# Batch-norm attention kernel: single-bank late images, full-precision apply for the last two, two-stage batch statistics, finer first store

A Trainium2 kernel in raw Bass, reviewed for correctness before it was run.

## The reference

~~~python
import numpy as np
import jax
import jax.numpy as jnp
def _softmax(x, axis=-1):
    return jax.nn.softmax(x, axis=axis)
def _gelu(x):
    return jax.nn.gelu(x, approximate=True)
def _silu(x):
    return jax.nn.silu(x)
def _sigmoid(x):
    return jax.nn.sigmoid(x)
def _layernorm(x, axis=-1, eps=1e-05):
    m = jnp.mean(x, axis=axis, keepdims=True)
    v = jnp.var(x, axis=axis, keepdims=True)
    return (x - m) / jnp.sqrt(v + eps)
def _scatter_add(tgt, idx, src, axis=0):
    return tgt.at[idx].add(src)
def _segment_sum(src, seg, n):
    return jax.ops.segment_sum(src, seg, n)
kernel_name = 'mk_conv_seq_d1_conv_nchw512_r4_563306'
def setup_inputs(seed: int=0):
    np.random.seed(seed)
    _w = jnp.asarray
    def _rec_inputs():
        import jax
        import jax.numpy as jnp
        _gk = jax.random.key(seed)
        x = -0.000125 + 0.9999 * jax.random.normal(jax.random.fold_in(_gk, 1), (16, 128, 16, 16), jnp.float32)
        return x
    x = _rec_inputs()
    def _L0_conv_setup():
        import jax, jax.numpy as jnp
        import numpy as np
        B, C, H, W, HEADS = (16, 128, 16, 16, 8)
        EPS = 1e-05
        key = jax.random.key(seed)
        ks = jax.random.split(key, 5)
        s = C ** (-0.5)
        return {'x': jax.random.normal(ks[0], (B, C, H, W), dtype=jnp.float32), 'Wq': jax.random.normal(ks[1], (C, C), dtype=jnp.float32) * s, 'Wk': jax.random.normal(ks[2], (C, C), dtype=jnp.float32) * s, 'Wv': jax.random.normal(ks[3], (C, C), dtype=jnp.float32) * s, 'Wo': jax.random.normal(ks[4], (C, C), dtype=jnp.float32) * s, 'gamma': jnp.ones((C,), dtype=jnp.float32), 'beta': jnp.zeros((C,), dtype=jnp.float32)}
    _L0_conv_all = _L0_conv_setup()
    _L0_conv_in = {k: v for k, v in _L0_conv_all.items() if k in ('Wq', 'Wk', 'Wv', 'Wo', 'gamma', 'beta')}
    del _L0_conv_all
    return {'x': x, 'L0_conv_Wq': _L0_conv_in['Wq'], 'L0_conv_Wk': _L0_conv_in['Wk'], 'L0_conv_Wv': _L0_conv_in['Wv'], 'L0_conv_Wo': _L0_conv_in['Wo'], 'L0_conv_gamma': _L0_conv_in['gamma'], 'L0_conv_beta': _L0_conv_in['beta']}
def reference(x, L0_conv_Wq, L0_conv_Wk, L0_conv_Wv, L0_conv_Wo, L0_conv_gamma, L0_conv_beta):
    import jax
    import jax.numpy as jnp
    def _L0_conv_ref(x, Wq, Wk, Wv, Wo, gamma, beta):
        import jax, jax.numpy as jnp
        import numpy as np
        B, C, H, W, HEADS = (16, 128, 16, 16, 8)
        EPS = 1e-05
        Bb, Cc, Hh, Ww = x.shape
        d = Cc // HEADS
        n = Hh * Ww
        def proj(Wt):
            return jnp.einsum('oc,bchw->bohw', Wt, x).reshape(Bb, HEADS, d, n)
        q = proj(Wq)
        k = proj(Wk)
        v = proj(Wv)
        k = jax.nn.softmax(k, axis=-2)
        context = jnp.einsum('bhdn,bhen->bhde', k, v)
        out = jnp.einsum('bhdn,bhde->bhen', q, context)
        out = out.reshape(Bb, Cc, Hh, Ww)
        out = jnp.einsum('oc,bchw->bohw', Wo, out)
        y = out + x
        mean = jnp.mean(y, axis=(0, 2, 3), keepdims=True)
        var = jnp.var(y, axis=(0, 2, 3), keepdims=True)
        yn = (y - mean) * jax.lax.rsqrt(var + EPS)
        return yn * gamma[None, :, None, None] + beta[None, :, None, None]
    def _gn(v, G=32, eps=1e-05):
        B_, C_, H_, W_ = v.shape
        g = v.reshape(B_, G, C_ // G, H_, W_)
        m = jnp.mean(g, axis=(2, 3, 4), keepdims=True)
        s = jnp.var(g, axis=(2, 3, 4), keepdims=True)
        return ((g - m) / jnp.sqrt(s + eps)).reshape(v.shape)
    def _ln_c(v, eps=1e-06):
        m = jnp.mean(v, axis=1, keepdims=True)
        s = jnp.var(v, axis=1, keepdims=True)
        return (v - m) / jnp.sqrt(s + eps)
    def _ln_t(v, eps=1e-05):
        m = jnp.mean(v, axis=-1, keepdims=True)
        s = jnp.var(v, axis=-1, keepdims=True)
        return (v - m) / jnp.sqrt(s + eps)
    def _to_tokens(v):
        B_, C_, H_, W_ = v.shape
        return v.reshape(B_, C_, H_ * W_).transpose(0, 2, 1)
    def _from_tokens(t, like):
        B_, C_, H_, W_ = like.shape
        return t.transpose(0, 2, 1).reshape(B_, C_, H_, W_)
    x = _L0_conv_ref(x, L0_conv_Wq, L0_conv_Wk, L0_conv_Wv, L0_conv_Wo, L0_conv_gamma, L0_conv_beta)
    return x
_drawn_inputs = setup_inputs
def setup_inputs(seed=0):
    import zlib
    import numpy as np
    out = dict(_drawn_inputs(seed))
    spreads = {'L0_conv_gamma': (1.0, 0.2), 'L0_conv_beta': (0.0, 0.1)}
    factors = {}
    for name, (base, spread) in spreads.items():
        noise = np.random.default_rng([zlib.crc32(name.encode()), seed]).standard_normal(out[name].shape)
        drawn = base * np.exp(spread * noise) if base else spread * noise
        out[name] = jnp.asarray(drawn.astype(out[name].dtype))
    for name, factor in factors.items():
        out[name] = (out[name] * factor).astype(out[name].dtype)
    return out
~~~

## The kernel before

This version passed the check below.

~~~python
from contextlib import ExitStack
import concourse.bass as bass
from concourse import mybir
ALU = mybir.AluOpType
ACT = mybir.ActivationFunctionType
AX = mybir.AxisListType
F32 = mybir.dt.float32
F32R = mybir.dt.float32r
BF16 = mybir.dt.bfloat16
B = 16
C = 128
N = 256
HEADS = 8
D = C // HEADS
CH = N // 128
T = 64
PAIRS = B // 2
GROUP = 4
EPS = 1e-5
LO_BY_VECTOR = 4
IN_PSUM = 8
WARM_UP = 7
X_PIECES = [(0, 1), (1, 2), (2, 4), (4, 6), (6, 8), (8, 10), (10, 12), (12, 14), (14, 16)]
STORES = [
    (0, 2, "vector"),
    (8, 10, "scalar"),
    (2, 4, "vector"),
    (4, 6, "vector"),
    (10, 12, "scalar"),
    (6, 8, "vector"),
    (12, 14, "vector"),
    (14, 16, "scalar"),
]
def attention_batchnorm(nc: bass.Bass, x, w, affine, out):
    with ExitStack() as ctx:
        def sb(name, shape, dt=F32):
            return ctx.enter_context(nc.sbuf_tensor(name, shape, dt))
        def sem(name):
            return ctx.enter_context(nc.semaphore(name))
        w_sb = sb("w_sb", [C, 4 * C])
        wkv = w_sb[:, 0:2 * C]
        wq = w_sb[:, 2 * C:3 * C]
        woT = w_sb[:, 3 * C:4 * C]
        wkv_hi = sb("wkv_hi", [C, 2 * C], F32R)
        wkv_lo = sb("wkv_lo", [C, 2 * C], F32R)
        same_head = sb("same_head", [C, C])
        identity = sb("identity", [C, GROUP, C], BF16)
        gamma_beta = sb("gamma_beta", [C, 2])
        x_sb = sb("x_sb", [C, B, N])
        y_sb = sb("y_sb", [C, B, N])
        x_hi = sb("x_hi", [C, B, N], F32R)
        x_lo = sb("x_lo", [C, B, N], F32R)
        k_max = sb("k_max", [128, B, CH, HEADS])
        probs = sb("probs", [128, B, CH, C])
        k_sum = sb("k_sum", [128, B, CH * HEADS])
        k_inv = sb("k_inv", [128, B, CH * HEADS])
        v_sb = sb("v_sb", [128, B, CH, C])
        ct_sb = sb("ct_sb", [C, B, C])
        u_sb = sb("u_sb", [C, B, C])
        a_hi = sb("a_hi", [C, B, C], F32R)
        a_lo = sb("a_lo", [C, B, C], F32R)
        stats = sb("stats", [C, PAIRS + 1, 6])
        mean_var = sb("mean_var", [C, 2])
        eps = sb("eps", [C, 1])
        std = sb("std", [C, 1])
        rstd = sb("rstd", [C, 1])
        mean_gamma = sb("mean_gamma", [C, 1])
        scale = sb("scale", [C, 1])
        shift = sb("shift", [C, 1])
        banks = ctx.enter_context(nc.psum_tensor("banks", [128, 8, 512], F32))
        def kv_bank(image):
            return (4, 6, 0, 2, 0, 2, 0, 2)[image // 2] + image % 2
        def kv_ps(lo, hi):
            return banks[:, kv_bank(lo):kv_bank(lo) + hi - lo, :].rearrange("n i (g c) -> n i g c", g=CH)
        def ct_ps(lo, hi):
            return banks[:, 4, 0:(hi - lo) * T].rearrange("e (b d) -> e b d", d=T)
        def u_ps(lo, hi):
            return banks[:, 5, 0:(hi - lo) * C].rearrange("d (b o) -> d b o", o=C)
        def a_ps(lo, hi):
            return banks[:, 6, 0:(hi - lo) * C].rearrange("c (b o) -> c b o", o=C)
        def y_ps(lo, hi):
            if lo >= B - 2:
                return banks[:, lo - B + 5:hi - B + 5, 0:N]
            bank = 7 if lo < IN_PSUM else (lo - IN_PSUM) // 2
            return banks[:, bank, lo % 2 * N:(lo % 2 + hi - lo) * N].rearrange("c (b n) -> c b n", n=N)
        wkv_landed = sem("wkv_landed")
        wqo_landed = sem("wqo_landed")
        affine_landed = sem("affine_landed")
        x_landed = [sem(f"x_landed{i}") for i in range(len(X_PIECES))]
        mask_step = sem("mask_step")
        consts_ready = sem("consts_ready")
        w_hi_ready = sem("w_hi_ready")
        w_lo_ready = sem("w_lo_ready")
        x_hi_ready = sem("x_hi_ready")
        x_lo_ready = sem("x_lo_ready")
        first_lo_ready = sem("first_lo_ready")
        kv_ready = sem("kv_ready")
        max_ready = sem("max_ready")
        shift_ready = sem("shift_ready")
        exp_ready = sem("exp_ready")
        sum_ready = sem("sum_ready")
        inv_ready = sem("inv_ready")
        probs_ready = sem("probs_ready")
        v_ready = sem("v_ready")
        ct_ready = sem("ct_ready")
        ct_masked = sem("ct_masked")
        u_ready = sem("u_ready")
        u_copied = sem("u_copied")
        a_ready = sem("a_ready")
        a_hi_ready = sem("a_hi_ready")
        a_lo_ready = sem("a_lo_ready")
        y_ready = sem("y_ready")
        y_copied = sem("y_copied")
        y_counted = sem("y_counted")
        aggregated = sem("aggregated")
        rstd_ready = sem("rstd_ready")
        mean_gamma_ready = sem("mean_gamma_ready")
        affine_ready = sem("affine_ready")
        std_ready = sem("std_ready")
        out_by_vector = sem("out_by_vector")
        out_by_scalar = sem("out_by_scalar")
        stored = sem("stored")
        def in_memory(t, lo, hi):
            if hi - lo == 1:
                return t[lo // 2, :, lo % 2 * N:(lo % 2 + 1) * N]
            return t[lo // 2:hi // 2].rearrange("p c n -> c p n")
        def on_chip(t, lo, hi):
            if hi - lo == 1:
                return t[:, lo, :]
            return t[:, lo:hi, :].rearrange("c (p i) n -> c p (i n)", i=2)
        def outputs(maker, instruction, done):
            for lo, hi, engine in STORES:
                if engine == maker:
                    source = y_sb[:, lo:hi, :] if lo < IN_PSUM else y_ps(lo, hi)
                    instruction(y_sb[:, lo:hi, :], source).then_inc(done, 1)
        block = ctx.enter_context(nc.Block())
        @block.sync
        def _(sp):
            def load(i):
                lo, hi = X_PIECES[i]
                sp.dma_start(on_chip(x_sb, lo, hi), in_memory(x, lo, hi)).then_inc(x_landed[i], 16)
            sp.dma_start(wkv, w[:, 0:2 * C]).then_inc(wkv_landed, 16)
            load(0)
            load(1)
            load(2)
            load(3)
            load(4)
            load(5)
            sp.dma_start(w_sb[:, 2 * C:4 * C], w[:, 2 * C:4 * C]).then_inc(wqo_landed, 16)
            load(6)
            load(7)
            load(8)
            sp.dma_start(gamma_beta[:, :], affine).then_inc(affine_landed, 16)
            vector_steps = scalar_steps = 0
            for lo, hi, maker in STORES:
                if maker == "vector":
                    vector_steps += 1
                    sp.wait_ge(out_by_vector, vector_steps)
                else:
                    scalar_steps += 1
                    sp.wait_ge(out_by_scalar, scalar_steps)
                sp.dma_start(in_memory(out, lo, hi), on_chip(y_sb, lo, hi)).then_inc(stored, 16)
            sp.wait_ge(stored, 16 * len(STORES))
        @block.gpsimd
        def _(pool):
            def split_lo(lo, hi):
                pool.wait_ge(x_hi_ready, hi)
                nc.gpsimd.tensor_tensor(x_lo[:, lo:hi, :], x_sb[:, lo:hi, :], x_hi[:, lo:hi, :].bitcast(F32),
                                        ALU.subtract).then_inc(x_lo_ready, hi - lo)
            def normalise(lo, hi):
                pool.wait_ge(inv_ready, hi)
                inv = k_inv[:, lo:hi, :].rearrange("n i (g o) -> n (i g) o", o=1)
                heads = probs[:, lo:hi].rearrange("n i g (h d) -> n (i g h) d", d=D)
                nc.gpsimd.tensor_tensor(heads, heads, inv.to_broadcast([128, (hi - lo) * CH * HEADS, D]),
                                        ALU.mult).then_inc(probs_ready, hi - lo)
            nc.gpsimd.memset(same_head[:, :], 1.0).then_inc(mask_step, 1)
            nc.gpsimd.memset(identity[:, :, :], 0.0).then_inc(mask_step, 1)
            pool.wait_ge(mask_step, 2)
            blocks = same_head[:, :].rearrange("p (h d) -> p h d", d=D)
            nc.gpsimd.affine_select(out=blocks, in_=blocks, compare_op=ALU.is_ge, fill=0.0, base=0,
                                    pattern=[[-D, HEADS], [0, D]], channel_multiplier=1).then_inc(mask_step, 1)
            pool.wait_ge(mask_step, 3)
            nc.gpsimd.affine_select(out=blocks, in_=blocks, compare_op=ALU.is_ge, fill=0.0, base=D - 1,
                                    pattern=[[D, HEADS], [0, D]], channel_multiplier=-1).then_inc(consts_ready, 1)
            nc.gpsimd.affine_select(out=identity[:, :, :], in_=identity[:, :, :], compare_op=ALU.not_equal,
                                    fill=1.0, base=0, pattern=[[0, GROUP], [-1, C]],
                                    channel_multiplier=1).then_inc(consts_ready, 1)
            split_lo(4, 6)
            normalise(0, 2)
            split_lo(6, 8)
            split_lo(8, 10)
            normalise(2, 4)
            split_lo(10, 12)
            split_lo(12, 14)
            normalise(4, 6)
            normalise(6, 8)
            split_lo(14, 16)
            normalise(8, 10)
            normalise(10, 12)
            normalise(12, 14)
            normalise(14, 16)
        @block.scalar
        def _(act):
            def split_hi(lo, hi):
                act.wait_ge(x_landed[X_PIECES.index((lo, hi))], 16)
                nc.scalar.activation(x_hi[:, lo:hi, :], x_sb[:, lo:hi, :], ACT.Copy).then_inc(x_hi_ready, hi - lo)
            def exponentials(lo, hi):
                act.wait_ge(shift_ready, hi)
                nc.scalar.activation(probs[:, lo:hi], probs[:, lo:hi], ACT.Exp).then_inc(exp_ready, hi - lo)
            def copy_values(lo, hi):
                act.wait_ge(shift_ready, hi)
                nc.scalar.activation(v_sb[:, lo:hi], kv_ps(lo, hi)[:, :, :, C:2 * C],
                                     ACT.Copy).then_inc(v_ready, hi - lo)
            def copy_u(lo, hi):
                act.wait_ge(u_ready, hi)
                nc.scalar.activation(u_sb[:, lo:hi, :], u_ps(lo, hi), ACT.Copy).then_inc(u_copied, hi - lo)
            def split_a_hi(lo, hi):
                act.wait_ge(a_ready, hi)
                nc.scalar.activation(a_hi[:, lo:hi, :], a_ps(lo, hi), ACT.Copy).then_inc(a_hi_ready, hi - lo)
            def copy_y(lo, hi):
                act.wait_ge(y_ready, hi)
                nc.scalar.activation(y_sb[:, lo:hi, :], y_ps(lo, hi), ACT.Copy).then_inc(y_copied, hi - lo)
            split_hi(0, 1)
            split_hi(1, 2)
            split_hi(2, 4)
            exponentials(0, 1)
            split_hi(4, 6)
            exponentials(1, 2)
            copy_values(0, 1)
            split_hi(6, 8)
            copy_values(1, 2)
            split_hi(8, 10)
            copy_values(2, 4)
            exponentials(2, 4)
            copy_values(4, 6)
            exponentials(4, 6)
            split_hi(10, 12)
            split_hi(12, 14)
            copy_u(0, 2)
            copy_values(6, 8)
            exponentials(6, 8)
            split_hi(14, 16)
            split_a_hi(0, 2)
            copy_values(8, 10)
            exponentials(8, 10)
            copy_y(0, 2)
            copy_u(2, 4)
            exponentials(10, 12)
            copy_values(10, 12)
            split_a_hi(2, 4)
            copy_u(4, 8)
            exponentials(12, 14)
            split_a_hi(4, 8)
            copy_y(2, 4)
            copy_values(12, 14)
            exponentials(14, 16)
            copy_u(8, 12)
            copy_y(4, 6)
            copy_values(14, 16)
            split_a_hi(8, 12)
            copy_y(6, 8)
            copy_u(12, 14)
            split_a_hi(12, 14)
            copy_u(14, 16)
            split_a_hi(14, 16)
            act.wait_ge(aggregated, 1)
            nc.scalar.activation(std[:, :], mean_var[:, 1:2], ACT.Sqrt, bias=eps[:, 0:1]).then_inc(std_ready, 1)
            act.wait_ge(affine_ready, 2)
            outputs("scalar", lambda to, of: nc.scalar.activation(to, of, ACT.Identity, bias=shift[:, 0:1],
                                                                  scale=scale[:, 0:1]), out_by_scalar)
        @block.vector
        def _(dve):
            def split_lo(lo, hi):
                dve.wait_ge(x_hi_ready, hi)
                nc.vector.tensor_tensor(x_lo[:, lo:hi, :], x_sb[:, lo:hi, :], x_hi[:, lo:hi, :].bitcast(F32),
                                        ALU.subtract).then_inc(first_lo_ready, hi - lo)
            def keys(lo, hi):
                return kv_ps(lo, hi)[:, :, :, 0:C].rearrange("n i g (h d) -> n (i g) h d", d=D)
            def largest_keys(lo, hi):
                dve.wait_ge(kv_ready, hi)
                nc.vector.tensor_reduce(k_max[:, lo:hi].rearrange("n i g h -> n (i g) h"), keys(lo, hi), AX.X,
                                        ALU.max).then_inc(max_ready, hi - lo)
            def shift_keys(lo, hi):
                dve.wait_ge(max_ready, hi)
                largest = k_max[:, lo:hi].rearrange("n i g (h o) -> n (i g) h o", o=1)
                nc.vector.tensor_tensor(probs[:, lo:hi].rearrange("n i g (h d) -> n (i g) h d", d=D), keys(lo, hi),
                                        largest.to_broadcast([128, (hi - lo) * CH, HEADS, D]),
                                        ALU.subtract).then_inc(shift_ready, hi - lo)
            def sum_heads(lo, hi):
                dve.wait_ge(exp_ready, hi)
                nc.vector.tensor_reduce(k_sum[:, lo:hi, :], probs[:, lo:hi].rearrange("n i g (h d) -> n (i g h) d", d=D),
                                        AX.X, ALU.add).then_inc(sum_ready, hi - lo)
            def invert_sums(lo, hi):
                dve.wait_ge(sum_ready, hi)
                nc.vector.reciprocal(k_inv[:, lo:hi, :], k_sum[:, lo:hi, :]).then_inc(inv_ready, hi - lo)
            def mask_context(lo, hi):
                dve.wait_ge(ct_ready, hi)
                if lo == 0:
                    dve.wait_ge(consts_ready, 2)
                mask = same_head[:, :].rearrange("e (o t d) -> e o t d", o=1, t=2).to_broadcast([C, hi - lo, 2, T])
                both = ct_ps(lo, hi).rearrange("e b (o d) -> e b o d", o=1).to_broadcast([C, hi - lo, 2, T])
                nc.vector.tensor_tensor(ct_sb[:, lo:hi, :].rearrange("e b (t d) -> e b t d", t=2), both, mask,
                                        ALU.mult).then_inc(ct_masked, hi - lo)
            def split_a_lo(lo, hi):
                dve.wait_ge(a_hi_ready, hi)
                nc.vector.tensor_tensor(a_lo[:, lo:hi, :], a_ps(lo, hi), a_hi[:, lo:hi, :].bitcast(F32),
                                        ALU.subtract).then_inc(a_lo_ready, hi - lo)
            def count_y(lo, hi):
                if lo < IN_PSUM:
                    dve.wait_ge(y_copied, hi)
                    y = y_sb[:, lo:hi, :]
                else:
                    dve.wait_ge(y_ready, hi)
                    y = y_ps(lo, hi)
                place = lo // 2 + (lo == B - 1)
                nc.vector.bn_stats(stats[:, place, :], y.rearrange("c b n -> c (b n)")).then_inc(y_counted, 1)
            nc.vector.memset(eps[:, :], EPS)
            dve.wait_ge(wkv_landed, 16)
            nc.vector.tensor_copy(wkv_hi[:, :], wkv).then_inc(w_hi_ready, 1)
            dve.wait_ge(w_hi_ready, 1)
            nc.vector.tensor_tensor(wkv_lo[:, :], wkv, wkv_hi[:, :].bitcast(F32), ALU.subtract).then_inc(w_lo_ready, 1)
            split_lo(0, 1)
            split_lo(1, 2)
            largest_keys(0, 1)
            shift_keys(0, 1)
            largest_keys(1, 2)
            shift_keys(1, 2)
            split_lo(2, 4)
            sum_heads(0, 2)
            invert_sums(0, 2)
            largest_keys(2, 4)
            shift_keys(2, 4)
            largest_keys(4, 6)
            shift_keys(4, 6)
            sum_heads(2, 4)
            mask_context(0, 2)
            invert_sums(2, 4)
            largest_keys(6, 8)
            sum_heads(4, 6)
            shift_keys(6, 8)
            largest_keys(8, 10)
            invert_sums(4, 6)
            shift_keys(8, 10)
            mask_context(2, 4)
            sum_heads(6, 8)
            split_a_lo(0, 2)
            invert_sums(6, 8)
            largest_keys(10, 12)
            sum_heads(8, 10)
            shift_keys(10, 12)
            count_y(0, 2)
            invert_sums(8, 10)
            sum_heads(10, 12)
            mask_context(4, 8)
            invert_sums(10, 12)
            largest_keys(12, 14)
            shift_keys(12, 14)
            largest_keys(14, 16)
            split_a_lo(2, 4)
            shift_keys(14, 16)
            sum_heads(12, 14)
            mask_context(8, 12)
            invert_sums(12, 14)
            split_a_lo(4, 8)
            count_y(2, 4)
            sum_heads(14, 16)
            invert_sums(14, 16)
            count_y(4, 6)
            mask_context(12, 14)
            split_a_lo(8, 12)
            count_y(6, 8)
            mask_context(14, 16)
            split_a_lo(12, 14)
            count_y(8, 10)
            count_y(10, 12)
            split_a_lo(14, 16)
            count_y(12, 14)
            count_y(14, 15)
            count_y(15, 16)
            dve.wait_ge(y_counted, PAIRS + 1)
            nc.vector.bn_aggr(mean_var[:, :], stats[:, :, :].rearrange("c p s -> c (p s)")).then_inc(aggregated, 1)
            dve.wait_ge(aggregated, 1)
            dve.wait_ge(affine_landed, 16)
            nc.vector.tensor_tensor(mean_gamma[:, :], mean_var[:, 0:1], gamma_beta[:, 0:1],
                                    ALU.mult).then_inc(mean_gamma_ready, 1)
            dve.wait_ge(std_ready, 1)
            nc.vector.reciprocal(rstd[:, :], std[:, :]).then_inc(rstd_ready, 1)
            dve.wait_ge(rstd_ready, 1)
            nc.vector.tensor_tensor(scale[:, :], rstd[:, :], gamma_beta[:, 0:1], ALU.mult).then_inc(affine_ready, 1)
            dve.wait_ge(mean_gamma_ready, 1)
            nc.vector.scalar_tensor_tensor(out=shift[:, :], in0=mean_gamma[:, :], scalar=rstd[:, 0:1],
                                           in1=gamma_beta[:, 1:2], op0=ALU.mult, op1=ALU.subtract,
                                           reverse1=True).then_inc(affine_ready, 1)
            dve.wait_ge(affine_ready, 2)
            outputs("vector", lambda to, of: nc.vector.tensor_scalar(to, of, scale[:, 0:1], shift[:, 0:1],
                                                                     ALU.mult, ALU.add), out_by_vector)
        @block.tensor
        def _(pe):
            def project(lo, hi):
                if lo == 0:
                    pe.wait_ge(w_hi_ready, 1)
                pe.wait_ge(x_hi_ready, hi)
                if lo >= 8:
                    pe.wait_ge(v_ready, hi - 4)
                def pass_over(image, xs, ws, start, stop):
                    for g in range(CH):
                        last = nc.tensor.matmul(kv_ps(image, image + 1)[:, 0, g, :], xs[:, image, g * 128:(g + 1) * 128],
                                                ws[:, :], start=start and g == 0, stop=stop, skip_group_check=True)
                    return last
                for image in range(lo, hi):
                    pass_over(image, x_hi, wkv_hi, True, False)
                if lo == 0:
                    pe.wait_ge(w_lo_ready, 1)
                for image in range(lo, hi):
                    pass_over(image, x_hi, wkv_lo, False, False)
                if lo < LO_BY_VECTOR:
                    pe.wait_ge(first_lo_ready, hi)
                else:
                    pe.wait_ge(x_lo_ready, hi - LO_BY_VECTOR)
                for image in range(lo, hi):
                    pass_over(image, x_lo, wkv_hi, False, True).then_inc(kv_ready, 1)
            def context(lo, hi):
                pe.wait_ge(probs_ready, hi)
                pe.wait_ge(v_ready, hi)
                if lo > 0:
                    pe.wait_ge(ct_masked, lo)
                for image in range(lo, hi):
                    ct = ct_ps(lo, hi)[:, image - lo, :]
                    for g in range(CH):
                        for t in range(0, C, T):
                            last = nc.tensor.matmul(ct[t:t + T, :], v_sb[:, image, g, t:t + T],
                                                    probs[:, image, g, t:t + T], start=(g == 0), stop=(g == CH - 1),
                                                    tile_position=(0, t), skip_group_check=True)
                last.then_inc(ct_ready, hi - lo)
            def times_wo(lo, hi):
                if lo == 0:
                    pe.wait_ge(wqo_landed, 16)
                pe.wait_ge(ct_masked, hi)
                if lo > 0:
                    pe.wait_ge(u_copied, lo)
                for image in range(lo, hi):
                    last = nc.tensor.matmul(u_ps(lo, hi)[:, image - lo, :], ct_sb[:, image, :], woT, start=True,
                                            stop=True, skip_group_check=True)
                last.then_inc(u_ready, hi - lo)
            def times_wq(lo, hi):
                a = a_ps(lo, hi).rearrange("c b o -> c (b o)")
                if lo == 0:
                    pe.wait_ge(v_ready, 4)
                    pe.wait_ge(consts_ready, 2)
                else:
                    pe.wait_ge(a_lo_ready, lo)
                nc.tensor.matmul(a, identity[:, 0, :], identity[:, 0:hi - lo, :].rearrange("c b o -> c (b o)"),
                                 start=True, stop=False)
                pe.wait_ge(u_copied, hi)
                nc.tensor.matmul(a, wq, u_sb[:, lo:hi, :].rearrange("d b o -> d (b o)"), start=False,
                                 stop=True).then_inc(a_ready, hi - lo)
            def apply(lo, hi):
                pe.wait_ge(a_hi_ready, hi)
                if lo >= IN_PSUM:
                    pe.wait_ge(v_ready, 14 if lo < 12 else 16)
                elif lo > 0:
                    pe.wait_ge(y_copied, lo)
                else:
                    pe.wait_ge(v_ready, 4)
                def pass_over(a, xs, start, stop):
                    for image in range(lo, hi):
                        first_of_bank = image in (lo, B - 1)
                        last = nc.tensor.matmul(y_ps(lo, hi)[:, image - lo, :], a[:, image, :], xs[:, image, :],
                                                start=start and first_of_bank, stop=stop, skip_group_check=True)
                        if stop:
                            last.then_inc(y_ready, 1)
                pass_over(a_hi, x_hi, True, False)
                pass_over(a_hi, x_lo, False, False)
                pe.wait_ge(a_lo_ready, hi)
                pass_over(a_lo, x_hi, False, True)
            zeros = nc.const_aps.tensor(0.0, [128, 128], F32)
            for _ in range(WARM_UP):
                nc.tensor.matmul(banks[:, 7, 0:128], zeros, zeros, start=True, stop=True)
            project(0, 1)
            project(1, 2)
            project(2, 4)
            project(4, 6)
            context(0, 2)
            project(6, 8)
            project(8, 10)
            times_wo(0, 2)
            context(2, 4)
            times_wq(0, 2)
            project(10, 12)
            times_wo(2, 4)
            apply(0, 2)
            project(12, 14)
            context(4, 8)
            times_wq(2, 4)
            project(14, 16)
            times_wo(4, 8)
            context(8, 12)
            times_wq(4, 8)
            apply(2, 4)
            times_wo(8, 12)
            apply(4, 6)
            context(12, 14)
            times_wq(8, 12)
            apply(6, 8)
            times_wo(12, 14)
            context(14, 16)
            times_wq(12, 14)
            apply(8, 10)
            times_wo(14, 16)
            apply(10, 12)
            times_wq(14, 16)
            apply(12, 14)
            apply(14, 16)
def kernel(x, L0_conv_Wq, L0_conv_Wk, L0_conv_Wv, L0_conv_Wo, L0_conv_gamma, L0_conv_beta):
    import numpy as np
    import concourse.bacc as bacc
    from concourse.bass_utils import run_bass_kernel_spmd
    x = np.asarray(x)
    shape = x.shape
    arrays = {
        "x_dram": np.ascontiguousarray(x.reshape(PAIRS, 2, C, N).transpose(0, 2, 1, 3)).reshape(PAIRS, C, 2 * N),
        "w_dram": np.concatenate([np.asarray(L0_conv_Wk).T, np.asarray(L0_conv_Wv).T,
                                  np.asarray(L0_conv_Wq), np.asarray(L0_conv_Wo).T], axis=1),
        "affine_dram": np.stack([np.asarray(L0_conv_gamma), np.asarray(L0_conv_beta)], axis=1),
    }
    nc = bacc.Bacc("TRN2", target_bir_lowering=False, num_devices=1)
    args = [nc.dram_tensor(n, a.shape, mybir.dt.from_np(a.dtype), kind="ExternalInput").ap()
            for n, a in arrays.items()]
    args.append(nc.dram_tensor("out_dram", (PAIRS, C, 2 * N), F32, kind="ExternalOutput").ap())
    attention_batchnorm(nc, *args)
    result = run_bass_kernel_spmd(nc, [arrays], core_ids=[0])
    pairs = result.results[0]["out_dram"].reshape(PAIRS, C, 2, N)
    return pairs.transpose(0, 2, 1, 3).reshape(shape)
~~~

## The change

The change shortens the tail before the batch-norm statistics are known. Images 12 to 15 each get a PSUM bank of their own, so each can be counted as soon as its matmuls end. Images 14 and 15 use one plain fp32 matmul from an unsplit `a_whole`, in place of three passes over hi and lo parts. Statistics of the first twelve images are folded early into one (count, mean, count × variance) triple, which leaves a shorter final `bn_aggr`, and the first output store is split so that writing out starts sooner.

~~~diff
--- before.py
+++ after.py
@@ -18,12 +18,15 @@
 GROUP = 4
 EPS = 1e-5
 LO_BY_VECTOR = 4
 IN_PSUM = 8
+ALONE = 12
+WHOLE = 14
 WARM_UP = 7
 X_PIECES = [(0, 1), (1, 2), (2, 4), (4, 6), (6, 8), (8, 10), (10, 12), (12, 14), (14, 16)]
 STORES = [
-    (0, 2, "vector"),
+    (0, 1, "vector"),
+    (1, 2, "vector"),
     (8, 10, "scalar"),
     (2, 4, "vector"),
     (4, 6, "vector"),
     (10, 12, "scalar"),
@@ -58,9 +61,11 @@
         ct_sb = sb("ct_sb", [C, B, C])
         u_sb = sb("u_sb", [C, B, C])
         a_hi = sb("a_hi", [C, B, C], F32R)
         a_lo = sb("a_lo", [C, B, C], F32R)
-        stats = sb("stats", [C, PAIRS + 1, 6])
+        a_whole = sb("a_whole", [C, B - WHOLE, C])
+        stats = sb("stats", [C, ALONE // 2, 6])
+        late_stats = sb("late_stats", [C, 3 + 6 * (B - ALONE)])
         mean_var = sb("mean_var", [C, 2])
         eps = sb("eps", [C, 1])
         std = sb("std", [C, 1])
         rstd = sb("rstd", [C, 1])
@@ -78,10 +83,10 @@
             return banks[:, 5, 0:(hi - lo) * C].rearrange("d (b o) -> d b o", o=C)
         def a_ps(lo, hi):
             return banks[:, 6, 0:(hi - lo) * C].rearrange("c (b o) -> c b o", o=C)
         def y_ps(lo, hi):
-            if lo >= B - 2:
-                return banks[:, lo - B + 5:hi - B + 5, 0:N]
+            if lo >= ALONE:
+                return banks[:, 2 + lo - ALONE:2 + hi - ALONE, 0:N]
             bank = 7 if lo < IN_PSUM else (lo - IN_PSUM) // 2
             return banks[:, bank, lo % 2 * N:(lo % 2 + hi - lo) * N].rearrange("c (b n) -> c b n", n=N)
         wkv_landed = sem("wkv_landed")
         wqo_landed = sem("wqo_landed")
@@ -107,12 +112,15 @@
         u_ready = sem("u_ready")
         u_copied = sem("u_copied")
         a_ready = sem("a_ready")
         a_hi_ready = sem("a_hi_ready")
+        a_whole_ready = sem("a_whole_ready")
         a_lo_ready = sem("a_lo_ready")
         y_ready = sem("y_ready")
         y_copied = sem("y_copied")
         y_counted = sem("y_counted")
+        early_aggregated = sem("early_aggregated")
+        early_counted = sem("early_counted")
         aggregated = sem("aggregated")
         rstd_ready = sem("rstd_ready")
         mean_gamma_ready = sem("mean_gamma_ready")
         affine_ready = sem("affine_ready")
@@ -216,8 +224,11 @@
                 nc.scalar.activation(u_sb[:, lo:hi, :], u_ps(lo, hi), ACT.Copy).then_inc(u_copied, hi - lo)
             def split_a_hi(lo, hi):
                 act.wait_ge(a_ready, hi)
                 nc.scalar.activation(a_hi[:, lo:hi, :], a_ps(lo, hi), ACT.Copy).then_inc(a_hi_ready, hi - lo)
+            def copy_whole_a():
+                act.wait_ge(a_ready, B)
+                nc.scalar.activation(a_whole[:, :, :], a_ps(WHOLE, B), ACT.Copy).then_inc(a_whole_ready, 1)
             def copy_y(lo, hi):
                 act.wait_ge(y_ready, hi)
                 nc.scalar.activation(y_sb[:, lo:hi, :], y_ps(lo, hi), ACT.Copy).then_inc(y_copied, hi - lo)
             split_hi(0, 1)
@@ -261,9 +272,9 @@
             copy_y(6, 8)
             copy_u(12, 14)
             split_a_hi(12, 14)
             copy_u(14, 16)
-            split_a_hi(14, 16)
+            copy_whole_a()
             act.wait_ge(aggregated, 1)
             nc.scalar.activation(std[:, :], mean_var[:, 1:2], ACT.Sqrt, bias=eps[:, 0:1]).then_inc(std_ready, 1)
             act.wait_ge(affine_ready, 2)
             outputs("scalar", lambda to, of: nc.scalar.activation(to, of, ACT.Identity, bias=shift[:, 0:1],
@@ -311,11 +322,22 @@
                     y = y_sb[:, lo:hi, :]
                 else:
                     dve.wait_ge(y_ready, hi)
                     y = y_ps(lo, hi)
-                place = lo // 2 + (lo == B - 1)
-                nc.vector.bn_stats(stats[:, place, :], y.rearrange("c b n -> c (b n)")).then_inc(y_counted, 1)
+                if lo < ALONE:
+                    counts = stats[:, lo // 2, :]
+                else:
+                    counts = late_stats[:, 3 + 6 * (lo - ALONE):9 + 6 * (lo - ALONE)]
+                nc.vector.bn_stats(counts, y.rearrange("c b n -> c (b n)")).then_inc(y_counted, 1)
+            def count_early():
+                dve.wait_ge(y_counted, ALONE // 2)
+                nc.vector.bn_aggr(late_stats[:, 1:3], stats[:, :, :].rearrange("c p s -> c (p s)")
+                                  ).then_inc(early_aggregated, 1)
+                dve.wait_ge(early_aggregated, 1)
+                nc.vector.tensor_scalar(late_stats[:, 2:3], late_stats[:, 2:3], float(ALONE * N), None,
+                                        ALU.mult).then_inc(early_counted, 1)
             nc.vector.memset(eps[:, :], EPS)
+            nc.vector.memset(late_stats[:, 0:1], float(ALONE * N))
             dve.wait_ge(wkv_landed, 16)
             nc.vector.tensor_copy(wkv_hi[:, :], wkv).then_inc(w_hi_ready, 1)
             dve.wait_ge(w_hi_ready, 1)
             nc.vector.tensor_tensor(wkv_lo[:, :], wkv, wkv_hi[:, :].bitcast(F32), ALU.subtract).then_inc(w_lo_ready, 1)
@@ -372,14 +394,16 @@
             mask_context(14, 16)
             split_a_lo(12, 14)
             count_y(8, 10)
             count_y(10, 12)
-            split_a_lo(14, 16)
-            count_y(12, 14)
+            count_early()
+            count_y(12, 13)
+            count_y(13, 14)
             count_y(14, 15)
             count_y(15, 16)
-            dve.wait_ge(y_counted, PAIRS + 1)
-            nc.vector.bn_aggr(mean_var[:, :], stats[:, :, :].rearrange("c p s -> c (p s)")).then_inc(aggregated, 1)
+            dve.wait_ge(early_counted, 1)
+            dve.wait_ge(y_counted, ALONE // 2 + B - ALONE)
+            nc.vector.bn_aggr(mean_var[:, :], late_stats[:, :]).then_inc(aggregated, 1)
             dve.wait_ge(aggregated, 1)
             dve.wait_ge(affine_landed, 16)
             nc.vector.tensor_tensor(mean_gamma[:, :], mean_var[:, 0:1], gamma_beta[:, 0:1],
                                     ALU.mult).then_inc(mean_gamma_ready, 1)
@@ -463,17 +487,21 @@
                 else:
                     pe.wait_ge(v_ready, 4)
                 def pass_over(a, xs, start, stop):
                     for image in range(lo, hi):
-                        first_of_bank = image in (lo, B - 1)
                         last = nc.tensor.matmul(y_ps(lo, hi)[:, image - lo, :], a[:, image, :], xs[:, image, :],
-                                                start=start and first_of_bank, stop=stop, skip_group_check=True)
+                                                start=start and image == lo, stop=stop, skip_group_check=True)
                         if stop:
                             last.then_inc(y_ready, 1)
                 pass_over(a_hi, x_hi, True, False)
                 pass_over(a_hi, x_lo, False, False)
                 pe.wait_ge(a_lo_ready, hi)
                 pass_over(a_lo, x_hi, False, True)
+            def apply_whole(image):
+                pe.wait_ge(a_whole_ready, 1)
+                pe.wait_ge(v_ready, 16)
+                nc.tensor.matmul(y_ps(image, image + 1)[:, 0, :], a_whole[:, image - WHOLE, :], x_sb[:, image, :],
+                                 start=True, stop=True, skip_group_check=True).then_inc(y_ready, 1)
             zeros = nc.const_aps.tensor(0.0, [128, 128], F32)
             for _ in range(WARM_UP):
                 nc.tensor.matmul(banks[:, 7, 0:128], zeros, zeros, start=True, stop=True)
             project(0, 1)
@@ -508,10 +536,12 @@
             apply(8, 10)
             times_wo(14, 16)
             apply(10, 12)
             times_wq(14, 16)
-            apply(12, 14)
-            apply(14, 16)
+            apply(12, 13)
+            apply(13, 14)
+            apply_whole(14)
+            apply_whole(15)
 def kernel(x, L0_conv_Wq, L0_conv_Wk, L0_conv_Wv, L0_conv_Wo, L0_conv_gamma, L0_conv_beta):
     import numpy as np
     import concourse.bacc as bacc
     from concourse.bass_utils import run_bass_kernel_spmd
~~~

## The check

The check is the build for the chip, then a run in the instruction-level simulator with its race detector on. The run must end, and the outputs must be finite and agree with the reference within bounds. The ways it can end:

A. it passes
B. a data race: two accesses to the same memory (SBUF, PSUM or DRAM) that nothing orders, a PSUM bank conflict among them
C. a semaphore race: a wait that different increments can meet, or an increment or clear that is not ordered with a wait and can change what the wait sees
D. deadlock or hang: instructions wait on each other for ever, whether the build finds the cycle, the simulator stops, or the run times out
E. NaN or inf turns up in an output or on the way
F. wrong values: finite, but they differ from the reference by more than the check allows
G. a read of memory that was never written or still holds another tile's data, or an access out of bounds
H. the build refuses the kernel: no space, an operand or instruction that the hardware rules do not allow, or a check of the builder such as low-precision accumulation
I. the chip stops the program with an error

## The review, before the run

**Reused PSUM banks (highest risk).** `y_ps` now puts images 12, 13, 14 and 15 in banks 2, 3, 4 and 5.
- Banks 2 and 3 last held the keys and values of images 14 and 15. `apply(12, 13)` and `apply(13, 14)` wait `v_ready` 16. `copy_values(14, 16)` itself waits `shift_ready` 16, so both the vector and the scalar reads are finished.
- Bank 4 is `ct_ps`, last read by `mask_context(14, 16)`. `apply_whole(14)` waits `a_whole_ready`. That goes back through `a_ready` 16, `u_copied` 16 and `u_ready` 16 to `ct_masked` 16, so it is ordered.
- Bank 5 is `u_ps`, last read by `copy_u(14, 16)`. The same chain passes through `u_copied` 16, so it is ordered.
- Bank 6: `times_wq(14, 16)` waits `a_lo_ready` 14, which the five remaining `split_a_lo` calls reach (2+2+4+4+2). Nothing writes the bank after `copy_whole_a` reads it.

**Concurrent bank access.** `count_y` of image 12, 13 or 14 reads one bank while PE fills the next. In the output phase Vector reads banks 2–3 and Scalar reads 0, 1 and 4–5. No bank is shared.

**Accumulation flags.** `start and image == lo` clears the bank once for each `apply` call. For (8, 10) and (10, 12) the second image finds cleared bits in disjoint columns and overwrites. Images 12 and 13 each start their own bank. `apply_whole` starts and stops in one matmul.

**Semaphore counts.**
- `y_ready`: 14 from `apply` plus 2 from `apply_whole` is 16, all from PE in order.
- `a_hi_ready` ends at 14, and no wait exceeds that. `apply(12, 13)` asks for 13, met at 14.
- `y_counted`: 6 pairs, then 4 single images. The waits are 6 and 10.
- `out_by_vector` reaches 6 and `out_by_scalar` 3. `stored` waits 16 × 9, matching nine stores.

**Deadlock.** Vector issues `mask_context(14, 16)` and `split_a_lo(12, 14)` before it blocks on `count_y(8, 10)`. PE needs nothing later from Vector to finish all sixteen images. Scalar's `copy_whole_a` needs only `times_wq(14, 16)`. No cycle exists.

**`a_whole` and `x_sb`.** `copy_whole_a` writes all of `[C, 2, C]` from `a_ps(WHOLE, B)`. `x_sb` is never overwritten. Its load is ordered before PE through `split_hi(14, 16)` and the `x_hi_ready` 16 wait in `project(14, 16)`. Both operands are plain F32, as in `times_wo`. The identity is already inside `a`, so the residual is kept.

**Statistics.** `late_stats` has 3 + 24 = 27 columns. Column 0 is 3072 from the memset, columns 1–2 come from the early `bn_aggr`, and columns 3:9, 9:15, 15:21 and 21:27 come from images 12 to 15. Every column is written before the final read.
- The early variance is multiplied by 12 × 256 = 3072, matching the twelve images in `stats`, which makes a count × variance entry. The eight late half-records hold 128 elements each, and 3072 + 1024 = 4096 is the full population.
- The previous version already mixed 512-element and 256-element records, so weighting by count was already relied on.
- The in-place scaling waits `early_aggregated`, and the last `bn_aggr` waits `early_counted`. The first memset has no semaphore, but many later waits on Vector's own increments cover it, as with `eps`.

**Space and indices.** SBUF grows by about 1 KiB per partition on roughly 140 KiB. Stores (0, 1) and (1, 2) use the one-image branch of `in_memory` and `on_chip`, already exercised by the loads.

**Least trusted place.** The hand-made triple deserves the least trust. It assumes that `bn_aggr` takes records of three with count × variance in the third place, and that 27 columns, not a multiple of six, are accepted. If the third entry were plain variance, the values would be wrong. If records had to come in sixes, the build or the run would stop. The deliberate multiplication by the count and the 3 + 6k layout agree with a record of three.

Chances: A 88%, B 3%, C 1%, D 1%, E 1%, F 3%, G 1%, H 2%, I 0%.

Forecast: A.

## The result

The version passed the check. It also gave the right result on a Trainium2 chip.

## Which parts matter

Each of these was run through the same check:

- the change without its part at lines 315 to 381 (from `place = lo // 2 + (lo == B - 1)`) of the kernel before: was refused by the build ("IndexError: index 6 for dimension 1 is out of range [0, 6) for [128, 6, 6]. Note bass does not support negative indexing. /   line 547, in kernel: attention_batchnorm(nc, *args) /   line 282, in attention_batchnorm: @block.vector")
- the change without its part at lines 467 to 513 (from `first_of_bank = image in (lo, B - 1)`) of the kernel before: deadlocked ("DeadlockException: Deadlock detected! / simulate(): machine quiescent with 11 timeline(s) still parked — deadlock: /   core 0 I-211: parked on SemWait { wait: SyncWait { sync_type: semaphore, id: 140, ant_name: Some("aggregated"), wait_mode: sem_ge_imm, wait_value: Some(1), wait_reg: None }, receive_overhead_ns: 8 }")

## Why

The version passed. The risky places below are taken with the code that closes each, except the meaning of the folded record, which rests on the result.

**Bank reuse by images 12 to 15.** `y_ps` now returns `banks[:, 2 + lo - ALONE:2 + hi - ALONE, 0:N]`, which is banks 2, 3, 4 and 5.
- Banks 2 and 3 last held the keys and values of images 14 and 15. `apply(12, 13)` and `apply(13, 14)` take `pe.wait_ge(v_ready, 14 if lo < 12 else 16)` with 16. `copy_values(14, 16)` raises `v_ready` to 16 only after waiting `shift_ready` 16, so both readers are done.
- Bank 4 is `ct_ps`. Its last reader is `mask_context(14, 16)`, and `times_wo(14, 16)` on the tensor engine already waited `ct_masked` 16.
- Bank 5 is `u_ps`. Its last reader is `copy_u(14, 16)`, and `times_wq(14, 16)` already waited `u_copied` 16.

**One start per bank.** The start condition becomes `start=start and image == lo`. The two-image calls now keep both images in one bank, so one clear is enough. Images 12 and 13 are separate calls, and `apply_whole` starts its own bank. Had `apply(12, 14)` stayed as one call with this condition, image 13 would enter bank 3 without a start. By the Trainium skill (PSUM — Partial Sum Buffer), a matmul without `first_mm` adds where the written bit is set, so it would add to old keys and values (not run).

**Moving images 14 and 15 off `a_hi` and `a_lo`.** The five remaining `split_a_hi` calls bring `a_hi_ready` to 2+2+4+4+2 = 14, and `a_lo_ready` also ends at 14. No wait may ask for more.

The run with the old tensor-engine part agrees with this. In code order, the old last call `apply(14, 16)` waits `a_hi_ready` 16. On Vector, `count_y(14, 15)` waits `y_ready` 15 and stands before `bn_aggr`. On Scalar, `act.wait_ge(aggregated, 1)` follows `copy_whole_a()`. The tensor engine parks at 14, `y_ready` stops at 14, Vector parks, and Scalar parks on `aggregated`. The deadlock message as printed shows one wait on `aggregated` and does not name its engine; the steps before it are read from the code. A leftover `split_a_lo(14, 16)` on Vector would park the same way (not run).

**Statistics storage.** `stats` shrank to `ALONE // 2` = 6 places. With the old `count_y`, `count_y(12, 14)` computes place 6, and the build refused it with "index 6 for dimension 1 is out of range [0, 6)". The new code sends the late images to `late_stats` columns 3 to 26.

**The folded record.** Column 0 holds 3072 from the memset. Columns 1 and 2 come from the early `bn_aggr`, and column 2 is then multiplied by `float(ALONE * N)` = 3072. `early_aggregated` orders the scaling and `early_counted` orders the final read. The wait of `ALONE // 2 + B - ALONE` = 10 equals six pair counts plus four single counts. If the third field did not need the count, the early variance would be about 3072 times too large. If the multiplication had been left out, the total variance would lose about three quarters. Either would change `rstd` grossly (not run).

**What is not settled.** No run varies the fold alone, so the meaning of the third field rests on the passing values, on the simulator and on the chip. No timing is shown, so whether the tail became shorter is open.

## On a chip

The result states that this version also gave the right output on a Trainium2 chip, so the three-field record and the 27-column `bn_aggr` work there for these inputs. The kernel inherits written bits from an earlier kernel. By the Trainium skill (PSUM — Partial Sum Buffer) those persist, and here the start flag on the first matmul of each `apply` and `apply_whole` call covers it for the outputs in `y_ps`.

## The review in hindsight

The forecast was right. Two steps decided it.

The semaphore count "`a_hi_ready` ends at 14, and no wait exceeds that" is the condition the second left-out run breaks. With the old `apply(14, 16)` the wait is for 16, and the machine deadlocked. The review checked the new wait of 13 in `apply(12, 13)` against the same total.

The statistics step worked the record layout out in numbers: 3 + 24 = 27 columns, 12 × 256 = 3072, and 3072 + 1024 = 4096. That supported the hand-made triple, and the passing values agree with it.

The review named that triple as the place deserving the least trust. This was fair, because nothing in the kernel states what `bn_aggr` expects in the third field. It did not mention that the shrunken `stats` tensor ties `count_y` to the change, which the first left-out run shows. However, its column count covers the new indexing, so this is no error.

## What to carry to other kernels

When a producer is taken off a semaphore, add up the increments that remain and compare the total with every wait on every engine. Here one old wait for 16 against a total of 14 parked the machine, and the message named a different semaphore further down the chain.

When a tensor is shrunk, recompute the largest index of each call that still writes to it.

When outputs move to other PSUM banks, recheck which matmul starts each bank, since by the Trainium skill (PSUM — Partial Sum Buffer) a start clears the written bits only in the bank and the 32-partition quadrants that its matmul writes.
